# A change to a kernel

A Trainium2 kernel in raw Bass. Each change is traced through the code before it is run; then its result is given, and at the end why.

## The inputs

From the reference program:

~~~python
kernel_name = 'mk_flamingo_gated_d1_seqx_r4_f37d0c'
~~~

The reference program's inputs, by name, type and shape:

~~~text
x: float32 [32, 128, 256]
ctx_1024: float32 [32, 128, 256]
g_xattn: float32 [1]
g_ffn: float32 [1]
L0_xattn_w_q: float32 [256, 256]
L0_xattn_b_q: float32 [256]
L0_xattn_w_k: float32 [256, 256]
L0_xattn_b_k: float32 [256]
L0_xattn_w_v: float32 [256, 256]
L0_xattn_b_v: float32 [256]
L0_xattn_w_o: float32 [256, 256]
L0_xattn_b_o: float32 [256]
L0_ffn_W1: float32 [8, 256, 1024]
L0_ffn_b1: float32 [8, 1024]
L0_ffn_W2: float32 [8, 1024, 256]
L0_ffn_b2: float32 [8, 256]
L0_ffn_Wr: float32 [256, 8]
L0_ffn_br: float32 [8]
~~~

## The kernel

This version passes the check below. Parts that the changes do not touch are left out, as marked.

~~~python
import concourse.bass as bass
from concourse import mybir
from contextlib import ExitStack
F32 = mybir.dt.float32
F32R = mybir.dt.float32r
F16 = mybir.dt.float16
BF16 = mybir.dt.bfloat16
I32 = mybir.dt.int32
ALU = mybir.AluOpType
ACT = mybir.ActivationFunctionType
AX = mybir.AxisListType.X
ADD_ALL = bass.bass_isa.ReduceOp.add
MAX_ALL = bass.bass_isa.ReduceOp.max
P = 128
B, S, D = 32, 128, 256
T = B * S
HEADS, DK = 16, 16
KC = D // P
H = 1024
HC = H // P
E = 8
GT = 2
NG = B // GT
# ... lines 24 to 30 left out
TILE = 2 * P
REG = T + TILE
ROW = D + E + 8
MAIN_TILES = (2 * T + E * (TILE - 1)) // TILE
ALL_TILES = E * T // TILE
# ... lines 36 to 41 stand in the diff
    def __call__(self, ins):
        self.k += 1
        ins.then_inc(self.sem, 1)
        self.eng.wait_ge(self.sem, self.k)
    def later(self, ins):
        self.k += 1
        ins.then_inc(self.sem, 1)
    def wait(self):
        self.eng.wait_ge(self.sem, self.k)
    def restart(self):
        if self.k:
            self.eng.sem_clear(self.sem)
        self.k = 0
def there(g):
    return 0 <= g < NG if isinstance(g, int) else True
def bass_flamingo(nc, x, ctx_in, g_xattn, g_ffn, w_q, b_q, w_k, b_k, w_v, b_v, w_o, b_o,
                  W1, b1, W2, b2, Wr, br, out):
    xs_dram = nc.dram_tensor("token_rows", [E * REG + TILE, ROW], F32, kind="Internal").ap()
    w_dram = nc.dram_tensor("split_weights", [E, 2, P, 2 * 2048], F16, kind="Internal").ap()
    with ExitStack() as stack:
        def sb(name, shape, dt=F32):
            return stack.enter_context(nc.sbuf_tensor(name, shape, dt))
        def sem(name):
            return stack.enter_context(nc.semaphore(name))
        wts = sb("wts", [P, E, 4 * 2048], F16)
# ... lines 67 to 71 left out
        stage = [passing[:, 4096 * i:4096 * (i + 1)].bitcast(F32) for i in range(2)]
        split = [passing[:, 8192 + 4096 * i:8192 + 4096 * (i + 1)].rearrange("p (a n) -> p a n", a=2)
                 for i in range(2)]
        ident = sb("ident", [P, P])
# ... lines 76 to 83 left out
        region0 = sb("region0", [P, 8])
        base = sb("base", [P, 8])
        mostsel = sb("mostsel", [P, GT])
# ... lines 87 to 89 left out
        power = sb("power", [P, GT])
        wscale = sb("wscale", [P, 2, 8])
        wsquares = sb("wsquares", [P, 2, 8])
# ... lines 93 to 98 stand in the diff
        experts(nc, env)
def attention_and_routing(nc, env):
# ... lines 101 to 112 stand in the diff
        def sem(name):
            return stack.enter_context(nc.semaphore(name))
        wq, wk, wv, wo = (sb(f"w{c}_sb", [P, KC, D]) for c in "qkvo")
# ... lines 116 to 141 left out
        ints = sb("ints", [P, 3, 8], I32)
        lg, mx, lgs = sb("lg", [P, GT, E]), sb("mx", [P, GT, 8]), sb("lgs", [P, GT, E])
        msk, msk16 = sb("msk", [P, GT, E]), sb("msk16", [P, GT, E], BF16)
# ... lines 145 to 151 stand in the diff
        SB = [bank[3], bank[4]]
        TB = [bank[5], bank[6]]
        OB = bank[7]
# ... lines 155 to 157 left out
        x_loaded, c_loaded, kst_ready, qst_ready, x2_stored, scattered, w_staged, w_stored = (
# ... lines 159 to 178 left out
        ex_ready, pos_psum, pos_read = sem("ex_ready"), sem("pos_psum"), sem("pos_read")
        slots_ready = sem("slots_ready")
# ... lines 181 to 187 stand in the diff
            order = [(cT_ready, 1, lambda i: i + 1), (xT_ready, 1, lambda i: i + 1),
                     (x2T_ready, -1, lambda i: 2 * i + 1), (aoT_ready, -1, lambda i: 2 * i + 2),
# ... lines 190 to 211 left out
        def arrived(eng, sems, g, par, dmas=1, ok=True):
            if ok:
                eng.wait_ge(sems[par], (g - par) * (8 * dmas) + 16 * dmas)
        def settled(eng):
            eng.sem_inc(waits_taken, 1)
# ... lines 217 to 219 left out
        with nc.Block() as block:
            @block.sync
            def _(sp):
# ... lines 223 to 226 left out
                def it(g, par, half):
# ... lines 228 to 279 left out
                    if there(g - 1):
                        sp.wait_ge(x2_ready, g * GT)
                        settled(sp)
                        sp.dma_start(group_rows(out, g - 1), x2[1 - par][:, :, :]).then_inc(x2_stored[1 - par], 16)
                        sp.wait_ge(w_low, g * 4)
                        settled(sp)
# ... lines 286 to 298 stand in the diff
                    settled(sp)
# ... lines 300 to 306 stand in the diff
                step.later(pool.memset(ident[:, :], 0.0))
                step.later(pool.memset(mask4[:, :, :], 0.0))
                step.later(pool.memset(earlier[:, :], 1.0))
                step.later(pool.memset(padrow[:, :], 0.0))
# ... lines 311 to 313 left out
                pool.iota(padrow[:, D + E:D + E + 1].bitcast(I32), pattern=[[0, 1]], base=T,
                          channel_multiplier=1).then_inc(consts, 1)
                pool.affine_select(out=ident[:, :], in_=ident[:, :], compare_op=ALU.not_equal,
                                   fill=1.0, base=0, pattern=[[-1, P]], channel_multiplier=1).then_inc(consts, 1)
                pool.affine_select(out=mask4[:, :, :], in_=mask4[:, :, :], compare_op=ALU.is_ge,
                                   fill=MASKED, base=0, pattern=[[0, 4], [-1, P]],
                                   channel_multiplier=1).then_inc(consts, 1)
                pool.affine_select(out=earlier[:, :], in_=earlier[:, :], compare_op=ALU.is_gt,
                                   fill=0.0, base=0, pattern=[[1, P]], channel_multiplier=-1).then_inc(consts, 1)
                pool.iota(ints[:, 0, :], pattern=[[1, 8]], base=0, channel_multiplier=0).then_inc(consts, 1)
                pool.iota(ints[:, 1, :], pattern=[[1, 8]], base=1, channel_multiplier=0).then_inc(consts, 1)
                pool.iota(ints[:, 2, :], pattern=[[REG, 8]], base=0, channel_multiplier=0).then_inc(consts, 1)
# ... lines 326 to 331 stand in the diff
                        if n in (1, 5) and there(g - 1):
                            b = n // 4
# ... lines 334 to 336 left out
                        if there(pg):
                            pool.wait_ge(exp_ready, pg * QUADS + q + 1)
                            settled(pool)
                            pool.affine_select(out=probs[q % 4][:, :, :], in_=probs[q % 4][:, :, :],
                                               compare_op=ALU.is_ge, fill=0.0, base=0,
                                               pattern=[[0, 4], [1, P]],
                                               channel_multiplier=-1).then_inc(probs_ready, 1)
                        if n == 5 and there(g + 1):
# ... lines 345 to 347 left out
                            pool.tensor_tensor(xb[1 - par][:, :, :], xin[1 - par][:, :, :],
                                               bo_all[:, :].unsqueeze(1).to_broadcast([P, GT, D]),
                                               ALU.add).then_inc(xb_ready, 1)
                        if n >= 4 and there(g - 2):
# ... lines 352 to 355 left out
                            pool.indirect_dma_start(
# ... lines 357 to 359 left out
                                bounds_check=E * REG - 1, oob_is_err=False).then_inc(scattered[par], 16)
                        if n == 7 and there(g):
# ... lines 362 to 364 left out
                            pool.partition_all_reduce(allsum[:, par, :], partsum[:, :], P, ADD_ALL).then_inc(w_total, 1)
                        if n == 7 and there(g + 2):
                            pool.wait_ge(var1_ready, g + 3)
                            when(pool, there(g + 1), xn_ready, g + 2)
# ... lines 369 to 374 stand in the diff
            def _(act):
                act.wait_ge(params, 16 * 16)
                act.activation(tgx[:, :], gates_in[:, 0:1], ACT.Tanh).then_inc(tanh_ready, 1)
                act.activation(tgf[:, :], gates_in[:, 1:2], ACT.Tanh).then_inc(tanh_ready, 1)
                def first_part(g, g1, par, n):
                    w, dst, ps, psum, done, restacked = (
# ... lines 381 to 387 left out
                    last.then_inc(done, 1)
                def it(g, par, half):
                    g1, p1 = g + 1, 1 - par
                    for n in range(QUADS):
# ... lines 392 to 394 left out
                        if there(pg):
# ... lines 396 to 398 left out
                            act.activation(probs[q % 4][:, :, :].rearrange("p a q -> p (a q)"), TB[q % 2][:, :],
                                           ACT.Exp, scale=float(DK) ** -0.5).then_inc(exp_ready, 1)
# ... lines 401 to 411 left out
                        if n in (2, 4) and there(g1):
                            dst, rest, left, done = ((keys, k_rest, k_left, k_second) if n == 2 else
                                                     (queries, q_rest, q_left, q_second))
                            act.wait_ge(left, g1 + 1)
                            act.activation(dst[:, 1, :, :], rest[:, :, :], ACT.Copy).then_inc(done, 1)
# ... lines 417 to 451 left out
            def _(dve):
# ... lines 453 to 464 left out
                dve.tensor_copy(ident16[:, :], ident[:, :]).then_inc(dve_consts, 1)
                step.wait()
                dve.wait_ge(tanh_ready, 2)
                dve.tensor_scalar(bo_all[:, :], bo_all[:, :], tgx[:, 0:1], None, ALU.mult).then_inc(bias_ready, 1)
                def variance(src, bn_, mv, done):
                    step(dve.bn_stats(bn_, src))
                    step(dve.bn_aggr(mv, bn_))
                    dve.tensor_scalar_add(mv[:, 1:2], mv[:, 1:2], EPS).then_inc(done, 1)
                def rest(g1, n):
                    w, dst, left, psum, first, done = ((1, keys, k_rest, PJB, k_first, k_left) if n == 1 else
# ... lines 475 to 481 left out
                    last.then_inc(done, 1)
                def third(g1, p1, n):
                    dst, left, second, done, restacked = (
# ... lines 485 to 488 left out
                    dve.tensor_tensor(dst[:, 2, :, :], left[:, :, :], dst[:, 1, :, :], ALU.subtract).then_inc(done, 1)
                def normalise(g, b):
# ... lines 491 to 495 left out
                    dve.tensor_tensor(ao[b][:, :, :], o[:, :, 0:DK],
                                      rden[:, :].unsqueeze(2).to_broadcast([P, HEADS, DK]),
                                      ALU.mult).then_inc(ao_ready, 1)
                def residual(g, b, psum, i):
# ... lines 500 to 503 left out
                    dve.scalar_tensor_tensor(out=x2[i][:, b, :], in0=psum[:, 0:D], scalar=tgx[:, 0:1],
                                             in1=xb[i][:, b, :], op0=ALU.mult, op1=ALU.add).then_inc(x2_ready, 1)
                    dve.wait_ge(x2_ready, t + 1)
                    variance(x2[i][:, b, :], bn[:, b, :], mv2[:, b, :], var2_ready)
                def norm2(g, b, i):
                    dve.wait_ge(rstd2_ready, g * GT + b + 1)
                    arrived(dve, scattered, g - 2, i, 4, there(g - 2))
                    dve.tensor_scalar(pay[i][:, b, 0:D], x2[i][:, b, :], mv2[:, b, 0:1], rs2[:, b:b + 1],
                                      ALU.subtract, ALU.mult).then_inc(xn2_ready, 1)
                def over_ranks(a):
                    return a.unsqueeze(2).to_broadcast([P, GT, 8, E])
                def it(g, par, half):
# ... lines 516 to 518 left out
                    for n in range(QUADS):
# ... lines 520 to 523 left out
                        if n == 2 and there(g - 2):
# ... lines 525 to 527 left out
                            dve.tensor_tensor(base[:, :], base[:, :], PJA[:, GT * E:GT * E + E],
                                              ALU.add).then_inc(pos_read, 1)
                        if there(g):
                            dve.wait_ge(s_psum, g * QUADS + n + 1)
                            when(dve, n >= 2 or there(g - 1), st_psum, g * QUADS + n - 1)
                            dve.tensor_reduce(rowmax[n % 2][:, :], SB[n % 2][:, :].rearrange("p (a k) -> p a k", a=4),
                                              AX, ALU.max).then_inc(max_ready, 1)
                        if n == 0 and there(g - 1):
# ... lines 536 to 539 left out
                            dve.tensor_scalar(wnow[:, p1:p1 + 1].bitcast(I32), ebits[:, :], -float(1 << 23),
                                              204.0 * (1 << 23), ALU.mult, ALU.add).then_inc(w_scaled, 1)
# ... lines 542 to 547 left out
                        if n in (2, 4, 5, 6) and there(g - 1):
# ... lines 549 to 551 left out
                            dve.scalar_tensor_tensor(out=split[p1][:, 1, c], in0=stage[p1][:, c],
                                                     scalar=wnow[:, p1:p1 + 1], in1=split[p1][:, 0, c],
                                                     op0=ALU.mult, op1=ALU.subtract).then_inc(w_low, 1)
# ... lines 555 to 565 left out
                        if n == 1 and there(g - 2):
# ... lines 567 to 578 left out
                            if True:
                                numbers = pay[par][:, :, D + E:D + E + 1].bitcast(I32)
                                step.later(dve.tensor_scalar(numbers, numbers, float(2 * GT * P), None, ALU.add))
                            step.later(dve.tensor_tensor(inv[:, :, :], rank0[:, :].unsqueeze(1).to_broadcast([P, GT, 8]),
                                                         cnt[:, :, E - 1:E].to_broadcast([P, GT, 8]), ALU.is_ge))
                            step(dve.tensor_tensor(sel[:, :, :, :], over_ranks(cm[:, :, :]),
# ... lines 585 to 592 stand in the diff
                                                     op1=ALU.add).then_inc(slots_ready, 1)
                            dve.wait_ge(slots_ready, g - 1)
                            step.later(dve.tensor_copy(all_slots[:, bass.ds((g - 2) * GT, GT), :], slots[:, :, :]))
                        if n in (2, 4) and there(g1):
                            third(g1, p1, n)
                        if n == 3 and there(g1):
                            dve.wait_ge(v_psum, g1 + 1)
                            when(dve, there(g - 1), pv_psum, g * QUADS)
                            dve.tensor_tensor(va[p1][:, :, :, 0:DK],
                                              PJB[:, :].rearrange("p (b h v) -> p b h v", b=GT, h=HEADS),
                                              bv_all[:, :].rearrange("p (h v) -> p h v", h=HEADS).unsqueeze(1)
                                              .to_broadcast([P, GT, HEADS, DK]), ALU.add).then_inc(va_ready, 1)
# ... lines 605 to 608 left out
                        if n == 7 and there(g + 2):
# ... lines 610 to 613 left out
                            step.wait()
# ... lines 615 to 617 left out
                            step.wait()
                            dve.tensor_scalar_add(mv1[:, :, 1:2], mv1[:, :, 1:2], EPS).then_inc(var1_ready, 1)
                        if n == 7 and there(g - 1):
                            dve.wait_ge(r_psum, g)
                            dve.tensor_tensor(lg[:, :, :], PJA[:, 0:GT * E].rearrange("p (b e) -> p b e", b=GT),
                                              br_all[:, :].unsqueeze(1).to_broadcast([P, GT, E]),
                                              ALU.add).then_inc(logits_read, 1)
# ... lines 625 to 629 left out
                            step.later(dve.tensor_tensor(msk[:, :, :], lg[:, :, :],
                                                         mx[:, :, 1:2].to_broadcast([P, GT, E]), ALU.is_ge))
                            dve.tensor_tensor(msk16[:, :, :], lg[:, :, :],
                                              mx[:, :, 1:2].to_broadcast([P, GT, E]), ALU.is_ge).then_inc(mask_ready, 1)
                            dve.tensor_tensor(lgs[:, :, :], lg[:, :, :], mx[:, :, 0:1].to_broadcast([P, GT, E]),
# ... lines 635 to 640 stand in the diff
                pe.wait_ge(params, 16 * 16)
                def transposes(parts, done):
                    for i, (src, n) in enumerate(parts):
                        last = pe.transpose(BT[:, i * P:(i + 1) * P], src, ident[:, :])
                    last.then_inc(done, 1)
# ... lines 646 to 649 left out
                def it(g, par, half):
                    g1, p1 = g + 1, 1 - par
                    for n in range(QUADS):
# ... lines 653 to 667 left out
                        if n == 0 and there(g - 1):
                            pe.wait_ge(aoT_ready, (g - 1) * GT + 1)
                            when(pe, there(g - 2), logits_read, g - 1)
                            product(PJA[:, 0:D], lambda k: aoT[0][:, k, :], lambda k: wo[:, k, :]).then_inc(o_psum, 1)
# ... lines 672 to 750 left out
                        if n == 4 and there(g - 1):
# ... lines 752 to 754 left out
                            product(PJB[:, 0:D], lambda k: aoT[1][:, k, :], lambda k: wo[:, k, :]).then_inc(o_psum, 1)
                        if n == 7 and there(g - 1):
# ... lines 757 to 760 left out
                            for b in range(GT):
                                last = product(PJA[:, b * E:(b + 1) * E], lambda k: x2T[:, k, b * P:(b + 1) * P],
# ... lines 763 to 773 stand in the diff
        def sem(name):
            return stack.enter_context(nc.semaphore(name))
        b2_all = sb("b2_all", [P, E, D])
        xs = [sb(f"xs{i}", [P, 2, ROW]) for i in range(4)]
        xh = [sb(f"xh{i}", [P, 2, KC, TILE], F16) for i in range(2)]
        hf = sb("hf", [P, HC, TILE])
# ... lines 780 to 806 stand in the diff
        h_psum, gelu_ready, split_ready = sem("h_psum"), sem("gelu_ready"), sem("split_ready")
        y_psum, yb_ready, yg_ready = sem("y_psum"), sem("yb_ready"), sem("yg_ready")
        dve_steps, pool_steps, waits_taken = sem("dve_steps"), sem("pool_steps"), sem("waits_taken")
        def settled(eng):
            eng.sem_inc(waits_taken, 1)
# ... lines 812 to 832 left out
        def expert_of(eng, i):
            return eng.value_load(tile_expert[0:1, bass.ds(i, 1)], min_val=0, max_val=E - 1)
        def added_value(i):
            return i * 16 + 16
# ... lines 837 to 877 stand in the diff
                        step(pool.tensor_copy(tie_idx[:, :], all_slots[:, bass.ds(t, 1), :].rearrange("p a r -> p (a r)")))
                        pool.indirect_dma_start(out=tie_row[:, :], out_offset=None, in_=xs_dram[:, :],
                                                in_offset=bass.IndirectOffsetOnAxis(ap=tie_idx[:, 0:1], axis=0)
                                                ).then_inc(ties_in, 16)
                        pool.wait_ge(ties_in, t * (16 * 7) + 16)
                        settled(pool)
                        for r in range(2, 8):
                            pool.indirect_dma_start(out=xs_dram[:, :],
                                                    out_offset=bass.IndirectOffsetOnAxis(ap=tie_idx[:, r:r + 1], axis=0),
                                                    in_=tie_row[:, :], in_offset=None, bounds_check=E * REG - 1,
                                                    oob_is_err=False).then_inc(ties_in, 16)
                        pool.wait_ge(ties_in, t * (16 * 7) + 16 * 7)
# ... lines 890 to 895 stand in the diff
                            pool.wait_ge(yg_ready, i * 2 + half + 1)
                            when(pool, half == 1 or before(i, 1), added[1 - half],
                                 added_value(i if half == 1 else i - 1))
                            settled(pool)
                            numbers = xs[m][:, half, D + E:D + E + 1].bitcast(I32)
                            pool.indirect_dma_start(
                                out=out[:, :], out_offset=bass.IndirectOffsetOnAxis(ap=numbers, axis=0),
                                in_=yg[m % 2][:, half, :], in_offset=None, compute_op=ALU.add
                                ).then_inc(added[half], 16)
                def last(tiles):
                    for half in range(2):
                        pool.wait_ge(added[half], added_value(tiles - 1))
                pipeline(pool, it, 0, MAIN_TILES)
                last(MAIN_TILES)
                ties = pool.value_load(mostint[0:1, 0:1], min_val=0, max_val=E)
                with pool.If(ties > 2):
                    pipeline(pool, it, MAIN_TILES, ALL_TILES)
# ... lines 913 to 920 stand in the diff
                        when(act, before(i + 2, 2), h_psum, (i + 1) * 4)
                        act.activation(xh[m % 2][:, 0, :, :], XT[:, :].rearrange("p (k t) -> p k t", k=KC), ACT.Copy,
# ... lines 923 to 933 left out
                    if there(0):
# ... lines 935 to 937 left out
                        for half in range(2):
                            act.activation(yg[m % 2][:, half, :], yb[m % 2][:, half, :], ACT.Copy,
                                           scale=xs[m][:, half, bass.ds(e + D, 1)]).then_inc(yg_ready, 1)
                all_tiles(act, it)
# ... lines 942 to 997 stand in the diff
                        dve.wait_ge(xhi_ready, i + 3)
                        dve.scalar_tensor_tensor(out=xh[m % 2][:, 1, :, :].rearrange("p k t -> p (k t)"),
                                                 in0=XT[:, :], scalar=X_SCALE,
                                                 in1=xh[m % 2][:, 0, :, :].rearrange("p k t -> p (k t)"),
                                                 op0=ALU.mult, op1=ALU.subtract).then_inc(xlo_ready, 1)
                    if there(1):
                        e = expert_of(dve, i + 1)
                        b = (m + 1) % 2
                        for quarter in range(4):
# ... lines 1007 to 1012 left out
                            dve.scalar_tensor_tensor(out=hh[b][:, 1, c, :].rearrange("p c t -> p (c t)"), in0=full,
                                                     scalar=hscale[:, bass.ds(e, 1)], in1=high,
                                                     op0=ALU.mult, op1=ALU.subtract).then_inc(split_ready, 1)
                    if there(0):
# ... lines 1017 to 1019 left out
                        dve.scalar_tensor_tensor(out=yb[m % 2][:, :, :],
# ... lines 1021 to 1023 left out
                                                 op0=ALU.mult, op1=ALU.add).then_inc(yb_ready, 1)
                    settled(dve)
                    step.restart()
                settled(dve)
                step.restart()
# ... lines 1029 to 1036 stand in the diff
                        expert[0] = expert[1] if m > 0 and not isinstance(i, int) else expert_of(pe, i)
                    if there(1):
                        expert[1] = expert_of(pe, i + 1)
                    if there(2):
                        pe.wait_ge(row_in[(m + 2) % 4], row_value(i + 2, (m + 2) % 4))
                        when(pe, before(i + 2, 1), xlo_ready, i + 2)
                        for k in range(KC):
                            for half in range(2):
                                at = k * TILE + half * P
                                last = pe.transpose(XT[:, at:at + P], xs[(m + 2) % 4][:, half, k * P:(k + 1) * P],
                                                    ident[:, :])
                        last.then_inc(xT_psum, 1)
                    if there(1):
# ... lines 1050 to 1055 stand in the diff
                                at = wp * 2048 + k * H + c * P
                                last = pe.matmul(HB[c // 2][:, c % 2 * TILE:(c % 2 + 1) * TILE],
                                                 wts[:, bass.ds(expert[1], 1), at:at + P], xh[b][:, xp, k, :],
# ... lines 1059 to 1107 left out
~~~

## The check

Each version is built for the chip and then run in the instruction-level simulator with its race detector on. The run must end, and the outputs must be finite and agree with the reference within bounds. A version can fail by a data race, a semaphore race, a deadlock, NaN or inf, wrong values, a read of memory that it has not written, or a refusal by the build. The simulator fills memory that was never written with NaN and refuses most reads of bytes that still belong to an earlier tile. The race detector takes semaphore waits and drains, with what follows from them, as order. Queue order serves between TensorE's matmuls and transposes, except in the row-tile case below; on another engine it does not order a compute instruction's write after an earlier compute instruction's read, whatever the distance. It also counts as data races, when nothing orders them, two engines on one PSUM bank and 32-partition quadrant, reads included; two matmuls from different row tiles of one tiling mode into one bank and quadrant; and two Pool instructions in which different Q7 cores both read or both write the same 16 partitions, the cores being counted from each operand's start partition. A wait on an engine's compute instruction covers its earlier compute instructions. Most reads of SBUF or PSUM bytes last written under another tensor's name are refused, padding included.

## Change 1, to the kernel above

~~~diff
--- before.py
+++ after.py
@@ -36,6 +36,9 @@
 EARLY = 4
 X_SCALE = 1024.0
 OFF_BIG = 1.0e6
+def load_weights(sp, wts, w_dram, e, done):
+    for layer in range(2):
+        sp.dma_start(wts[:, e, 4096 * layer:4096 * (layer + 1)], w_dram[e, layer]).then_inc(done, 16)
 class Links:
     def __init__(self, eng, sem):
         self.eng, self.sem, self.k = eng, sem, 0
@@ -93,6 +96,22 @@
         padrow = sb("padrow", [P, ROW])
         all_slots = sb("all_slots", [P, B, 8], I32)
         b1t = sb("b1t", [P, E, HC])
+        gscale, hscale, yscale = sb("gscale", [P, E]), sb("hscale", [P, E]), sb("yscale", [P, E])
+        small = sb("small", [P, 6, E])
+        smallint = sb("smallint", [P, 3, E], I32)
+        b1sq = sb("b1sq", [P, E, HC])
+        pcol, minus_T = sb("pcol", [P, 1]), sb("minus_T", [P, 2, E])
+        padidx = sb("padidx", [P, 2, E], I32)
+        most = sb("most", [P, 2])
+        mostint = sb("mostint", [P, 1], I32)
+        tile_no = sb("tile_no", [1, ALL_TILES])
+        past = sb("past", [1, ALL_TILES, E])
+        te, ts = sb("te", [1, ALL_TILES]), sb("ts", [1, ALL_TILES])
+        tile_no_int = te[:, :].bitcast(I32)
+        tile_expert, tile_row = sb("tile_expert", [1, ALL_TILES], I32), sb("tile_row", [1, ALL_TILES], I32)
+        numbers_made, pad_rows_ready, table_ready = sem("numbers_made"), sem("pad_rows_ready"), sem("table_ready")
+        b1_sums, b1_total, most_ready, most_total = sem("b1_sums"), sem("b1_total"), sem("most_ready"), sem("most_total")
+        scales_ready, weights_in = sem("scales_ready"), sem("weights_in")
         bank = [stack.enter_context(nc.psum_tensor(f"bank{i}", [P, 512], F32)) for i in range(8)]
         env = dict(locals())
         attention_and_routing(nc, env)
@@ -101,12 +120,12 @@
     (x, ctx_in, g_xattn, g_ffn, w_q, b_q, w_k, b_k, w_v, b_v, w_o, b_o, W1, b1, W2, Wr, br, out,
      xs_dram, w_dram, bank, qst, kst, ident, negident, ident16, mask4, earlier, ones16, rank1,
      rank0, ones8, region0, base, mostsel, tgx, tgf, gates_in, power, wscale, wsquares, padrow,
-     b1t, stage, split, all_slots, wts) = (env[k] for k in (
+     b1t, stage, split, all_slots, wts, tile_no_int, numbers_made, weights_in) = (env[k] for k in (
          "x", "ctx_in", "g_xattn", "g_ffn", "w_q", "b_q", "w_k", "b_k", "w_v", "b_v", "w_o", "b_o",
          "W1", "b1", "W2", "Wr", "br", "out", "xs_dram", "w_dram", "bank", "qst", "kst", "ident",
          "negident", "ident16", "mask4", "earlier", "ones16", "rank1", "rank0", "ones8", "region0",
          "base", "mostsel", "tgx", "tgf", "gates_in", "power", "wscale", "wsquares", "padrow",
-         "b1t", "stage", "split", "all_slots", "wts"))
+         "b1t", "stage", "split", "all_slots", "wts", "tile_no_int", "numbers_made", "weights_in"))
     with ExitStack() as stack:
         def sb(name, shape, dt=F32):
             return stack.enter_context(nc.sbuf_tensor(name, shape, dt))
@@ -145,7 +164,7 @@
         ex, em, esum, erec = sb("ex", [P, GT, E]), sb("em", [P, GT, E]), sb("esum", [P, GT]), sb("erec", [P, GT])
         cnt, cm, inv = sb("cnt", [P, GT, E]), sb("cm", [P, GT, E]), sb("inv", [P, GT, E])
         pos, slotf = sb("pos", [P, GT, E]), sb("slotf", [P, GT, E])
-        sel, selpos = sb("sel", [P, GT, 8, E]), sb("selpos", [P, GT, 8, E])
+        sel = sb("sel", [P, GT, 8, E])
         slots = sb("slots", [P, GT, 8], I32)
         BT = bank[0]
         PJA, PJB = bank[1], bank[2]
@@ -181,7 +200,6 @@
         w_sums, w_total, w_scaled = sem("w_sums"), sem("w_total"), sem("w_scaled")
         w_high, w_low = sem("w_high"), sem("w_low")
         mask_ready = sem("mask_ready")
-        early_weights = sem("early_weights")
         dve_consts, waits_taken = sem("dve_consts"), sem("waits_taken")
         dve_steps, pool_steps = sem("dve_steps"), sem("pool_steps")
         def bt_before(g, k):
@@ -286,13 +304,15 @@
                         e = half - (1 - par)
                         rows = w_dram[bass.ds(e, 1), 1 - par, :, :].rearrange("a p n -> p (a n)")
                         sp.dma_start(rows, split[1 - par].rearrange("p a n -> p (a n)")).then_inc(w_stored[1 - par], 16)
-                    if isinstance(g, int) and g == NG - 2:
-                        for i in range(2):
-                            arrived(sp, w_stored, 2 * (EARLY - 1) + i, i)
-                            settled(sp)
-                        for e in range(EARLY):
-                            sp.dma_start(wts[:, e, :].rearrange("p (a n) -> p a n", a=2),
-                                         w_dram[e].rearrange("a p n -> p a n")).then_inc(early_weights, 16)
+                    if isinstance(g, int) and g >= NG - 2:
+                        e = g - (NG - 2)
+                        if e == 0:
+                            for i in range(2):
+                                arrived(sp, w_stored, 2 * (EARLY - 1) + i, i)
+                                settled(sp)
+                        else:
+                            sp.wait_ge(weights_in, 16 * 2 * e)
+                        load_weights(sp, wts, w_dram, e, weights_in)
                 loop_over_groups(sp, it)
                 for i in range(2):
                     arrived(sp, x2_stored, NG - 2 + i, i)
@@ -300,7 +320,6 @@
                     arrived(sp, w_stored, NG - 2 + i, i)
                     settled(sp)
                 sp.wait_ge(params, 16 * 16)
-                sp.wait_ge(early_weights, 16 * EARLY)
             @block.gpsimd
             def _(pool):
                 step = Links(pool, pool_steps)
@@ -326,6 +345,8 @@
                 for i in range(2):
                     pool.iota(pay[i][:, :, D + E:D + E + 1].bitcast(I32), pattern=[[P, GT], [0, 1]],
                               base=(i - 2) * GT * P, channel_multiplier=1).then_inc(consts, 1)
+                pool.iota(tile_no_int, pattern=[[1, ALL_TILES]], base=0, channel_multiplier=0
+                          ).then_inc(numbers_made, 1)
                 def it(g, par, half):
                     for n in range(QUADS):
                         q, pg = (QUADS - 1, g - 1) if n == 0 else (n - 1, g)
@@ -369,6 +390,12 @@
                             pool.tensor_tensor(rs1[:, :], mv1[:, :, 1], power[:, 0:GT],
                                                ALU.pow).then_inc(rstd1_ready, 1)
                 loop_over_groups(pool, it)
+                pool.wait_ge(env["most_ready"], 1)
+                pool.partition_all_reduce(env["most"][:, 1:2], env["most"][:, 0:1], P,
+                                          MAX_ALL).then_inc(env["most_total"], 1)
+                pool.wait_ge(env["b1_sums"], 1)
+                pool.partition_all_reduce(env["small"][:, 1, :], env["small"][:, 0, :], P,
+                                          ADD_ALL).then_inc(env["b1_total"], 1)
                 for i in range(2):
                     arrived(pool, scattered, NG - 2 + i, i, 4)
             @block.scalar
@@ -585,8 +612,8 @@
                                                    rank1[:, :].unsqueeze(1).unsqueeze(3).to_broadcast([P, GT, 8, E]),
                                                    ALU.is_equal))
                         if n == 2 and there(g - 2):
-                            step(dve.tensor_tensor(selpos[:, :, :, :], sel[:, :, :, :], over_ranks(pos[:, :, :]), ALU.mult))
-                            step(dve.tensor_reduce(slotf[:, :, :], selpos[:, :, :, :], AX, ALU.add))
+                            step(dve.tensor_tensor(sel[:, :, :, :], sel[:, :, :, :], over_ranks(pos[:, :, :]), ALU.mult))
+                            step(dve.tensor_reduce(slotf[:, :, :], sel[:, :, :, :], AX, ALU.add))
                             arrived(dve, scattered, g - 3, p1, 4, there(g - 3))
                             dve.scalar_tensor_tensor(out=slots[:, :, :], in0=inv[:, :, :], scalar=OFF_BIG,
                                                      in1=slotf[:, :, :], op0=ALU.mult,
@@ -635,6 +662,7 @@
                                               ALU.subtract).then_inc(shifted_ready, 1)
                             dve.wait_ge(shifted_ready, g)
                 loop_over_groups(dve, it)
+                tile_table(dve, step, env)
             @block.tensor
             def _(pe):
                 pe.wait_ge(dve_consts, 1)
@@ -763,11 +791,72 @@
                                                lambda k: wr[:, k, :])
                             last.then_inc(r_psum, 1)
                 loop_over_groups(pe, it)
+def tile_table(dve, step, env):
+    (region0, base, mostsel, wscale, wsquares, padrow, b1t, gscale, hscale, yscale, small, smallint,
+     b1sq, pcol, minus_T, padidx, most, mostint, tile_no_int, tile_no, past, te, ts, tile_expert,
+     tile_row, numbers_made, pad_rows_ready, table_ready, b1_sums, b1_total, most_ready, most_total,
+     scales_ready) = (env[k] for k in (
+         "region0", "base", "mostsel", "wscale", "wsquares", "padrow", "b1t", "gscale", "hscale",
+         "yscale", "small", "smallint", "b1sq", "pcol", "minus_T", "padidx", "most", "mostint",
+         "tile_no_int", "tile_no", "past", "te", "ts", "tile_expert", "tile_row", "numbers_made",
+         "pad_rows_ready", "table_ready", "b1_sums", "b1_total", "most_ready", "most_total",
+         "scales_ready"))
+    dve.tensor_reduce(most[:, 0:1], mostsel[:, :], AX, ALU.max).then_inc(most_ready, 1)
+    step.later(dve.tensor_copy(pcol[:, :], padrow[:, D + E:D + E + 1].bitcast(I32)))
+    step(dve.tensor_tensor(b1sq[:, :, :], b1t[:, :, :], b1t[:, :, :], ALU.mult))
+    dve.tensor_reduce(small[:, 0, :], b1sq[:, :, :], AX, ALU.add).then_inc(b1_sums, 1)
+    for half in range(2):
+        step.later(dve.memset(minus_T[:, half, :], float(half * P - T)))
+    step.wait()
+    for half in range(2):
+        dve.scalar_tensor_tensor(out=padidx[:, half, :], in0=base[:, :], scalar=pcol[:, 0:1],
+                                 in1=minus_T[:, half, :], op0=ALU.add, op1=ALU.add
+                                 ).then_inc(pad_rows_ready, 1)
+    step(dve.tensor_tensor(small[:, 2, :], base[:, :], region0[:, :], ALU.subtract))
+    step(dve.tensor_scalar(smallint[:, 0, :], small[:, 2, :], float(TILE - 1), None, ALU.add))
+    step(dve.tensor_scalar(smallint[:, 1, :], smallint[:, 0, :], TILE.bit_length() - 1, None, ALU.logical_shift_right))
+    step.later(dve.memset(small[:, 4, :], 1.0))
+    step(dve.tensor_copy(small[:, 3, :], smallint[:, 1, :]))
+    step.later(dve.tensor_tensor_scan(small[:, 5, :], small[:, 4, :], small[:, 3, :], 0.0, ALU.mult, ALU.add))
+    dve.wait_ge(numbers_made, 1)
+    step(dve.tensor_copy(tile_no[:, :], tile_no_int))
+    def by_tile(a):
+        return a.unsqueeze(1).to_broadcast([1, ALL_TILES, E])
+    step(dve.tensor_tensor(past[:, :, :], tile_no[:, :].unsqueeze(2).to_broadcast([1, ALL_TILES, E]),
+                           by_tile(small[0:1, 5, :]), ALU.is_ge))
+    step(dve.tensor_reduce(te[:, :], past[:, :, :], AX, ALU.add))
+    step(dve.tensor_tensor(past[:, :, :], past[:, :, :], by_tile(small[0:1, 3, :]), ALU.mult))
+    step.later(dve.tensor_scalar(tile_expert[:, :], te[:, :], float(E - 1), None, ALU.min))
+    step(dve.tensor_reduce(ts[:, :], past[:, :, :], AX, ALU.add))
+    step(dve.tensor_tensor(ts[:, :], tile_no[:, :], ts[:, :], ALU.subtract))
+    step.later(dve.tensor_scalar(te[:, :], te[:, :], float(REG), None, ALU.mult))
+    step(dve.tensor_scalar(ts[:, :], ts[:, :], float(TILE), None, ALU.mult))
+    step(dve.tensor_tensor(ts[:, :], ts[:, :], te[:, :], ALU.add))
+    step(dve.tensor_scalar(tile_row[:, :], ts[:, :], float(E * REG), None, ALU.min))
+    dve.wait_ge(most_total, 1)
+    dve.tensor_copy(mostint[:, :], most[:, 1:2]).then_inc(table_ready, 1)
+    one = float(1 << 23)
+    dve.tensor_scalar(gscale[:, :].bitcast(I32), wscale[:, 0, :].bitcast(I32), -1.0, 244 * one,
+                      ALU.mult, ALU.add)
+    dve.wait_ge(b1_total, 1)
+    step(dve.scalar_tensor_tensor(out=small[:, 0, :], in0=wsquares[:, 0, :], scalar=256.0,
+                                  in1=small[:, 1, :], op0=ALU.mult, op1=ALU.add))
+    step(dve.tensor_scalar(small[:, 0, :], small[:, 0, :], 2.0, None, ALU.mult))
+    step(dve.tensor_scalar(smallint[:, 0, :], small[:, 0, :].bitcast(I32), 24, None, ALU.logical_shift_right))
+    step(dve.tensor_scalar(hscale[:, :].bitcast(I32), smallint[:, 0, :], -one, 204 * one,
+                           ALU.mult, ALU.add))
+    step.later(dve.tensor_scalar(small[:, 0, :].bitcast(I32), hscale[:, :].bitcast(I32), -1.0, 254 * one,
+                                 ALU.mult, ALU.add))
+    step(dve.tensor_scalar(small[:, 1, :].bitcast(I32), wscale[:, 1, :].bitcast(I32), -1.0, 254 * one,
+                           ALU.mult, ALU.add))
+    dve.tensor_tensor(yscale[:, :], small[:, 0, :], small[:, 1, :], ALU.mult).then_inc(scales_ready, 1)
 def experts(nc, env):
     (out, b2, xs_dram, w_dram, bank, wts, ident, region0, base, mostsel, wscale, wsquares, padrow,
-     b1t, all_slots) = (env[k] for k in (
-         "out", "b2", "xs_dram", "w_dram", "bank", "wts", "ident", "region0", "base", "mostsel",
-         "wscale", "wsquares", "padrow", "b1t", "all_slots"))
+     b1t, all_slots, gscale, hscale, yscale, padidx, mostint, tile_expert, tile_row, weights_in) = (
+         env[k] for k in (
+             "out", "b2", "xs_dram", "w_dram", "bank", "wts", "ident", "region0", "base", "mostsel",
+             "wscale", "wsquares", "padrow", "b1t", "all_slots", "gscale", "hscale", "yscale", "padidx",
+             "mostint", "tile_expert", "tile_row", "weights_in"))
     with ExitStack() as stack:
         def sb(name, shape, dt=F32):
             return stack.enter_context(nc.sbuf_tensor(name, shape, dt))
@@ -780,27 +869,13 @@
         hh = [sb(f"hh{i}", [P, 2, HC, TILE], F16) for i in range(2)]
         yb = [sb(f"yb{i}", [P, 2, D]) for i in range(2)]
         yg = [sb(f"yg{i}", [P, 2, D]) for i in range(2)]
-        gscale, hscale, yscale = sb("gscale", [P, E]), sb("hscale", [P, E]), sb("yscale", [P, E])
-        small = sb("small", [P, 6, E])
-        smallint = sb("smallint", [P, 3, E], I32)
-        b1sq = sb("b1sq", [P, E, HC])
-        pcol, minus_T = sb("pcol", [P, 1]), sb("minus_T", [P, 2, E])
-        padidx = sb("padidx", [P, 2, E], I32)
-        most = sb("most", [P, 2])
-        mostint = sb("mostint", [P, 1], I32)
-        tile_no_int, tile_no = sb("tile_no_int", [1, ALL_TILES], I32), sb("tile_no", [1, ALL_TILES])
-        past, pastn = sb("past", [1, ALL_TILES, E]), sb("pastn", [1, ALL_TILES, E])
-        te, ts = sb("te", [1, ALL_TILES]), sb("ts", [1, ALL_TILES])
-        tile_expert, tile_row = sb("tile_expert", [1, ALL_TILES], I32), sb("tile_row", [1, ALL_TILES], I32)
         tie_idx = sb("tie_idx", [P, 8], I32)
         tie_row = sb("tie_row", [P, ROW])
         XT = bank[0]
         HB = bank[1:5]
         YB = [bank[5], bank[6]]
-        weights_in, b2_in, pads_in, ties_in = sem("weights_in"), sem("b2_in"), sem("pads_in"), sem("ties_in")
-        numbers_made, pad_rows_ready, table_ready = sem("numbers_made"), sem("pad_rows_ready"), sem("table_ready")
-        b1_sums, b1_total, most_ready, most_total = sem("b1_sums"), sem("b1_total"), sem("most_ready"), sem("most_total")
-        scales_ready, rows_placed = sem("scales_ready"), sem("rows_placed")
+        b2_in, pads_in, ties_in = sem("b2_in"), sem("pads_in"), sem("ties_in")
+        rows_placed = sem("rows_placed")
         row_in = [sem(f"row_in{i}") for i in range(4)]
         added = [sem(f"added{i}") for i in range(2)]
         xT_psum, xhi_ready, xlo_ready = sem("xT_psum"), sem("xhi_ready"), sem("xlo_ready")
@@ -837,41 +912,38 @@
         with nc.Block() as block:
             @block.sync
             def _(sp):
-                for e in range(EARLY, E):
-                    sp.dma_start(wts[:, e, :].rearrange("p (a n) -> p a n", a=2),
-                                 w_dram[e].rearrange("a p n -> p a n")).then_inc(weights_in, 16)
                 sp.dma_start(b2_all[:, :, :].rearrange("p e d -> p (e d)"), b2.partition_broadcast(P)).then_inc(b2_in, 16)
                 sp.wait_ge(rows_placed, 1)
-                sp.wait_ge(table_ready, 1)
                 def it(i, m, there):
                     if there(2):
                         j = i + 2
                         when(sp, before(j, 4), added[1], added_value(i - 2))
                         settled(sp)
                         row = sp.value_load(tile_row[0:1, bass.ds(j, 1)], min_val=0, max_val=E * REG)
+                        sp.wait_ge(pads_in, expert_of(sp, j) * (16 * 2) + 16 * 2)
+                        settled(sp)
                         sp.dma_start(xs[(m + 2) % 4][:, :, :],
                                      xs_dram[bass.ds(row, TILE), :].rearrange("(h p) r -> p h r", h=2)
                                      ).then_inc(row_in[(m + 2) % 4], 16)
+                    if isinstance(i, int) and -1 <= i <= 1:
+                        for e in {-1: (EARLY,), 0: (EARLY + 1,), 1: range(EARLY + 2, E)}[i]:
+                            sp.wait_ge(weights_in, 16 * 2 * e)
+                            load_weights(sp, wts, w_dram, e, weights_in)
                 all_tiles(sp, it)
-                sp.wait_ge(weights_in, 16 * (E - EARLY))
+                sp.wait_ge(weights_in, 16 * 2 * E)
                 sp.wait_ge(b2_in, 16)
             @block.gpsimd
             def _(pool):
                 step = Links(pool, pool_steps)
-                pool.iota(tile_no_int[:, :], pattern=[[1, ALL_TILES]], base=0, channel_multiplier=0).then_inc(numbers_made, 1)
-                pool.wait_ge(most_ready, 1)
-                pool.partition_all_reduce(most[:, 1:2], most[:, 0:1], P, MAX_ALL).then_inc(most_total, 1)
-                pool.wait_ge(b1_sums, 1)
-                pool.partition_all_reduce(small[:, 1, :], small[:, 0, :], P, ADD_ALL).then_inc(b1_total, 1)
-                pool.wait_ge(pad_rows_ready, 2)
-                for e in range(E):
+                def padding(e):
+                    if e > 0:
+                        pool.wait_ge(pads_in, 16 * 2 * e)
                     for half in range(2):
                         pool.indirect_dma_start(
                             out=xs_dram[:, :],
                             out_offset=bass.IndirectOffsetOnAxis(ap=padidx[:, half, e:e + 1], axis=0),
                             in_=padrow[:, :], in_offset=None).then_inc(pads_in, 16)
-                pool.wait_ge(pads_in, 16 * 2 * E)
-                pool.wait_ge(table_ready, 1)
+                padding(0)
                 ties = pool.value_load(mostint[0:1, 0:1], min_val=0, max_val=E)
                 with pool.If(ties > 2):
                     with pool.Fori(0, B) as t:
@@ -890,6 +962,9 @@
                         settled(pool)
                         step.restart()
                 pool.sem_inc(rows_placed, 1)
+                for e in range(1, E):
+                    padding(e)
+                pool.wait_ge(pads_in, 16 * 2 * E)
                 def it(i, m, there):
                     if there(0):
                         for half in range(2):
@@ -913,8 +988,6 @@
                     last(ALL_TILES)
             @block.scalar
             def _(act):
-                act.wait_ge(scales_ready, 1)
-                act.wait_ge(table_ready, 1)
                 def it(i, m, there):
                     if there(2):
                         act.wait_ge(xT_psum, i + 3)
@@ -942,56 +1015,6 @@
             @block.vector
             def _(dve):
                 step = Links(dve, dve_steps)
-                dve.tensor_reduce(most[:, 0:1], mostsel[:, :], AX, ALU.max).then_inc(most_ready, 1)
-                step.later(dve.tensor_copy(pcol[:, :], padrow[:, D + E:D + E + 1].bitcast(I32)))
-                step(dve.tensor_tensor(b1sq[:, :, :], b1t[:, :, :], b1t[:, :, :], ALU.mult))
-                dve.tensor_reduce(small[:, 0, :], b1sq[:, :, :], AX, ALU.add).then_inc(b1_sums, 1)
-                for half in range(2):
-                    step.later(dve.memset(minus_T[:, half, :], float(half * P - T)))
-                step.wait()
-                for half in range(2):
-                    dve.scalar_tensor_tensor(out=padidx[:, half, :], in0=base[:, :], scalar=pcol[:, 0:1],
-                                             in1=minus_T[:, half, :], op0=ALU.add, op1=ALU.add
-                                             ).then_inc(pad_rows_ready, 1)
-                step(dve.tensor_tensor(small[:, 2, :], base[:, :], region0[:, :], ALU.subtract))
-                step(dve.tensor_scalar(smallint[:, 0, :], small[:, 2, :], float(TILE - 1), None, ALU.add))
-                step(dve.tensor_scalar(smallint[:, 1, :], smallint[:, 0, :], TILE.bit_length() - 1, None, ALU.logical_shift_right))
-                step.later(dve.memset(small[:, 4, :], 1.0))
-                step(dve.tensor_copy(small[:, 3, :], smallint[:, 1, :]))
-                step.later(dve.tensor_tensor_scan(small[:, 5, :], small[:, 4, :], small[:, 3, :], 0.0, ALU.mult, ALU.add))
-                dve.wait_ge(numbers_made, 1)
-                step(dve.tensor_copy(tile_no[:, :], tile_no_int[:, :]))
-                def by_tile(a):
-                    return a.unsqueeze(1).to_broadcast([1, ALL_TILES, E])
-                step(dve.tensor_tensor(past[:, :, :], tile_no[:, :].unsqueeze(2).to_broadcast([1, ALL_TILES, E]),
-                                       by_tile(small[0:1, 5, :]), ALU.is_ge))
-                step.later(dve.tensor_tensor(pastn[:, :, :], past[:, :, :], by_tile(small[0:1, 3, :]), ALU.mult))
-                step(dve.tensor_reduce(te[:, :], past[:, :, :], AX, ALU.add))
-                step.later(dve.tensor_scalar(tile_expert[:, :], te[:, :], float(E - 1), None, ALU.min))
-                step(dve.tensor_reduce(ts[:, :], pastn[:, :, :], AX, ALU.add))
-                step(dve.tensor_tensor(ts[:, :], tile_no[:, :], ts[:, :], ALU.subtract))
-                step.later(dve.tensor_scalar(te[:, :], te[:, :], float(REG), None, ALU.mult))
-                step(dve.tensor_scalar(ts[:, :], ts[:, :], float(TILE), None, ALU.mult))
-                step(dve.tensor_tensor(ts[:, :], ts[:, :], te[:, :], ALU.add))
-                step(dve.tensor_scalar(tile_row[:, :], ts[:, :], float(E * REG), None, ALU.min))
-                dve.wait_ge(most_total, 1)
-                dve.tensor_copy(mostint[:, :], most[:, 1:2]).then_inc(table_ready, 1)
-                one = float(1 << 23)
-                dve.tensor_scalar(gscale[:, :].bitcast(I32), wscale[:, 0, :].bitcast(I32), -1.0, 244 * one,
-                                  ALU.mult, ALU.add)
-                dve.wait_ge(b1_total, 1)
-                step(dve.scalar_tensor_tensor(out=small[:, 0, :], in0=wsquares[:, 0, :], scalar=256.0,
-                                              in1=small[:, 1, :], op0=ALU.mult, op1=ALU.add))
-                step(dve.tensor_scalar(small[:, 0, :], small[:, 0, :], 2.0, None, ALU.mult))
-                step(dve.tensor_scalar(smallint[:, 0, :], small[:, 0, :].bitcast(I32), 24, None, ALU.logical_shift_right))
-                step(dve.tensor_scalar(hscale[:, :].bitcast(I32), smallint[:, 0, :], -one, 204 * one,
-                                       ALU.mult, ALU.add))
-                step.later(dve.tensor_scalar(small[:, 0, :].bitcast(I32), hscale[:, :].bitcast(I32), -1.0, 254 * one,
-                                             ALU.mult, ALU.add))
-                step(dve.tensor_scalar(small[:, 1, :].bitcast(I32), wscale[:, 1, :].bitcast(I32), -1.0, 254 * one,
-                                       ALU.mult, ALU.add))
-                dve.tensor_tensor(yscale[:, :], small[:, 0, :], small[:, 1, :], ALU.mult).then_inc(scales_ready, 1)
-                dve.wait_ge(scales_ready, 1)
                 dve.wait_ge(b2_in, 16)
                 def it(i, m, there):
                     if there(2):
@@ -1029,8 +1052,6 @@
                 all_tiles(dve, it)
             @block.tensor
             def _(pe):
-                pe.wait_ge(weights_in, 16 * (E - EARLY))
-                pe.wait_ge(table_ready, 1)
                 expert = {}
                 def it(i, m, there):
                     if there(0):
@@ -1050,6 +1071,8 @@
                         b = (m + 1) % 2
                         terms = [(wp, xp, k) for wp, xp in ((0, 0), (0, 1), (1, 0)) for k in range(KC)]
                         pe.wait_ge(xlo_ready, i + 2)
+                        pe.wait_ge(weights_in, expert[1] * (16 * 2) + 16 * 2)
+                        settled(pe)
                         for c in range(HC):
                             when(pe, c % 2 == 0 and before(i + 1, 1), gelu_ready, i * 4 + c // 2 + 1)
                             for q, (wp, xp, k) in enumerate(terms):
~~~

### Trace

1. The diff, hunk by hunk.
 - `load_weights` is new: two DMAs per expert into `wts`, each adding 16 to `done`.
 - About 20 small tensors and 10 semaphores (`weights_in` among them) move into the outer stack. `tile_no_int` becomes `te` bitcast.
 - `env` unpacking grows. `selpos` and `early_weights` go.
 - Sync in the first phase loads one expert per group from g = NG-2 on, and its final `early_weights` wait goes.
 - Pool gains an iota into `te` and two all-reduces after its loop.
 - Vector computes `selpos` in place in `sel` and calls `tile_table` after its loop.
 - In `experts`, sync loads experts 4 to 7 at i = -1, 0, 1 and waits `pads_in` per row tile. Pool issues expert 0's padding first and the rest after `rows_placed`. PE waits `weights_in` per expert.
 - Scalar, vector, PE, sync and pool lose their `table_ready`, `scales_ready` and `pad_rows_ready` waits.

2. Shapes of the weight loads. `w_dram[e, layer]` is [128, 4096] F16, and `wts[:, e, 4096*layer:4096*(layer+1)]` is [128, 4096] F16. Layers 0 and 1 cover 0..8191, the layout the old rearrange gave. PE indexes `wp * 2048 + k * H + c * P`, unchanged.

3. Which experts load in the first phase? NG = 16. Vector work guarded by `there(g - 2)` needs g up to 17, so the group loop ends at 17. g = 14, 15, 16, 17 gives e = 0, 1, 2, 3, which is exactly EARLY = 4. At e = 0 sync waits for the stores of groups 6 and 7, which finish experts 0 to 3. Loads 1, 2, 3 come after that on the same queue. `loop_over_groups` is not printed, but the old `g == NG - 2` test already needed integers there.

4. Values of `weights_in`. Load 0 brings it to 32. Load 1 waits 32 and brings 64, load 2 waits 64, load 3 waits 96 and brings 128. In `experts`, i = -1 waits 16·2·4 = 128 and loads 4; i = 0 waits 160 and loads 5; i = 1 waits 192, loads 6, waits 224, loads 7. The last wait is 16·2·8 = 256. PE waits 32e + 32. Can engines of a later load fill that count early? The DMA skill page warns of exactly this for shared semaphores. Here load e+1 is issued only once the count is 32(e+1), so only loads 0..e can supply it. Both DMAs of a load must finish for any wait to pass. No semaphore race.

5. Is load 3 still in flight when the first phase ends? It may be. It writes `wts`, an outer tensor, and its semaphore is outer too. PE waits at least 128 before using expert 3. The staging buffers in `passing` cannot lie in experts 0..3, since the old version loaded those at g = 14 with staging still active. The loads into 4..7 come after the phase boundary.

6. Would sync reach i = 1 as an integer? `all_tiles` is left out. `when(sp, before(j, 4), added[1], added_value(i - 2))` needs j ≥ 4 in a loop body that waits unconditionally, which points to peeled trips for i = -2..1. None of those waits on `added`, so loads 4..7 are issued before sync can depend on the output adds. PE waiting for expert 7 therefore makes no cycle.

7. Padding. `padding(0)` issues two DMAs, giving 32. Padding e waits 32e and brings 32(e+1), up to 256. Sync waits `expert_of(sp, j) * 32 + 32`, reached only by paddings 0..e. Pool waits for nothing from sync between `rows_placed` and the last padding, so no cycle arises.

8. Can a row-tile read overlap a later padding write in `xs_dram`? Padding for e lands at base[e] + half·128 + p, inside region e: at most 4096 + 255 = 4351, and REG is 4352. A tile of e reads within ceil(n/256)·256 ≤ 4096 rows of its region. Surplus tiles take row E·REG and expert 7, so they wait for all paddings. The bytes are disjoint. The tie scatter overlaps only with padding 0, on rows counted below base. Concurrent indirect writes to disjoint rows were already in flight, as the four scatters per group show, so the detector does not treat each as the whole tensor.

9. `tile_table` on vector, start. `mostsel` and `base` were last written at g = 17, n = 1 and n = 2. The `step(...)` calls of the later n = 2 block wait on subsequent vector instructions, which covers both. The skill says a vector read after write needs a wait even on one engine; those waits supply it. `pcol` reads `padrow`, written by pool constants long before; many later pool semaphores have been taken by vector.

10. `tile_no_int`. Pool writes `te` and increments `numbers_made`. Vector waits for 1, copies to `tile_no` and waits through `step`; only then does the reduce write `te`. It is the same tensor name, so no foreign-name read. Python names: `env = dict(locals())` is taken after all of them exist, and all three unpackings match in order and count.

11. In-place forms. `past` holds the comparison; `step(reduce te)` completes, then `past` is multiplied by the counts, then reduced into `ts`. `tile_expert` reads `te` in a `later`, covered by the next `step` before `te` is scaled. `sel` is read and written at the same elements, then reduced; the printed code does not use it afterwards. Values are unchanged.

12. Pool's tail waits `most_ready`, then `b1_sums`. Vector produces both before waiting `most_total` and `b1_total`. No cycle. `small[:, 0, :]` is rewritten only after `b1_total`.

13. Removed waits. All table and scale results now cross the end of the first Block. `yscale`'s last write has no waiting reader. The phases already depended on that boundary: the `b2_all` DMA writes reused space at once, and PE uses banks the vector engine used. The skill does not say what the boundary emits; a drain and barrier there would cover these values.

14. Link counts. `dve_steps` in `tile_table` continues from the loop's restarts. In `experts`, k begins at 0 and `restart` clears only if k is nonzero, so bodies stay consistent.

15. Space. The first phase gains about 7.3 KiB per partition (`past` 4096, `tile_no`, `te`, `ts`, `tile_expert`, `tile_row` 512 each, the rest under 1 KiB) and loses 512 for `selpos`. The total rests on lines left out, so it stays open. `experts` shrinks by `pastn` and `tile_no_int`.

16. Weighing. No deadlock, semaphore race or value change was found. The riskiest new access is PE reading `wts` for a freshly loaded expert, closed by `pe.wait_ge(weights_in, expert[1] * (16 * 2) + 16 * 2)` with the chained loads. Remaining risks are first-phase SBUF space and the drain at the Block end for `yscale`. The forecast is a pass.

Verdict before the run: it passes the check (chance of passing: 76 in 100).

### Result

The version passed the check.

## Why change 1 passed

A near version failed with a semaphore race:

~~~text
SemaphoreRace: DVE (I-2446) clears semaphore 181:dve_steps from 15 to 0 but is not ordered after these increments of it, which may then land after it:
  DVE (I-2445) (incremented it to 15)
~~~

From that version to this one:

~~~diff
--- before.py
+++ after.py
@@ -663,5 +663,4 @@
                             dve.wait_ge(shifted_ready, g)
                 loop_over_groups(dve, it)
-                step.restart()
                 tile_table(dve, step, env)
             @block.tensor
~~~

The easy break was reuse of the vector engine's `dve_steps` count where the group loop meets `tile_table`. This version runs `tile_table` straight after `loop_over_groups(dve, it)`, so `k` and the semaphore carry on together. In the printed code the last trip's final counted instruction is likely the `step.later` copy into `all_slots`: `later` increments and never waits. Inside `tile_table` one more `later` copy follows, then `step(dve.tensor_tensor(b1sq...` waits for the full count, which covers the pending increment.

The near version has `step.restart()` between the two. `restart` issues `sem_clear` whenever `k` is nonzero and does not wait. Its run reports DVE (I-2446) clearing `dve_steps` from 15 to 0, not ordered after DVE (I-2445), which raised it to 15. An increment landing after the clear would leave the count one too high, and a later `wait_ge` could pass early. That I-2445 is the `all_slots` copy is likely; the message names no operand.

The deciding rule comes from the message and `Links`: a clear must be ordered after every earlier increment, and for a compute instruction's increment position on the same queue does not do that. The new work across the two phases also held: each `load_weights` call after the first comes behind a wait for the full count of the loads before it, so no later DMA fills an earlier wait, the hazard that the Trainium skill's DMA page describes for shared semaphores.

On a chip. No chip run of this version is shown, and a pass in the simulator leaves that open.

The trace in hindsight. The forecast was right. Step 4 carried most of it: the chained waits 128, 160, 192 and 224 leave `weights_in` no early fill. Step 1 is false in "10 semaphores": nine move out. Step 14 said `dve_steps` "continues from the loop's restarts" but never asked whether the last `step.later` is waited on before a clear, the place where the near version broke. That step, and steps 3 and 6, leaned on left-out loops. Steps 13 and 15 left the Block boundary and the SBUF total open; the pass settles both for the build and the simulator only. The new tensors recount to 7440 bytes, as step 15 had it.

To carry over. When code that uses a counted semaphore is moved behind a loop, check whether the last increment before the seam is waited on. Carrying the count on is sound, while a clear there needs a wait or an explicit drain first.
